# A change to a kernel

A Trainium2 kernel in raw Bass. Each change is traced through the code before it is run; then its result is given, and at the end why.

## The inputs

From the reference program:

~~~python
kernel_name = 'mk_xattn_ffn_d1_seqx_r2_b9cb98'
~~~

The reference program's inputs, by name, type and shape:

~~~text
x: float32 [16, 512, 512]
ctx_1024: float32 [16, 120, 512]
L0_xattn_Wq: float32 [512, 512]
L0_xattn_Wk: float32 [512, 512]
L0_xattn_Wv: float32 [512, 512]
L0_xattn_Wo: float32 [512, 512]
L0_ffn_w_gate: float32 [1536, 512]
L0_ffn_w_up: float32 [1536, 512]
L0_ffn_w_down: float32 [512, 1536]
~~~

## The kernel

This version passes the check below. Parts that the changes do not touch are left out, as marked.

~~~python
import numpy as np
import concourse.bass as bass
from concourse import mybir
from contextlib import ExitStack
FP32 = mybir.dt.float32
FP16 = mybir.dt.float16
I16 = mybir.dt.int16
I32 = mybir.dt.int32
ALU = mybir.AluOpType
ACT = mybir.ActivationFunctionType
AX = mybir.AxisListType
B, S, D, NH, SK, F = 16, 512, 512, 16, 120, 1536
NO = F // 128
NU = 4 * B
NC = 3 * B
QMAX = 32767.0
QS = 4.0
MS = 64.0
SM_SCALE = 1.0 / (float(np.sqrt(32.0)) * QS * QS)
TOP = 16384.0
XS = 1024.0
# ... lines 22 to 30 stand in the diff
    first = sum(n for t, n in KV_STEPS.items() if t < s)
    return range(first, first + KV_STEPS.get(s, 0))
def rotations():
    out = []
    for s in range(-1, NU):
        if s >= 0:
            out.append(("q", s))
        out += [("k", i) for i in kv_at(s) if i % 8 < 4]
    return out
ROTS = rotations()
ROT = {what: n for n, what in enumerate(ROTS)}
def normal_at(s):
    b, c = divmod(s - 13, 4)
    return [4 * b + 2 * c, 4 * b + 2 * c + 1] if 0 <= b < B and c < 2 else []
def w_step(k):
    return 15 + 4 * k
def build(nc, x, ctxt, wq, wk, wv, wo, w_gate, w_up, w_down, cosq, sinq, cosk, sink, eye, out, scr):
    x1_d, g_d, gq_d, up_d, xt_d, wt_d, sr_d = scr
    stack = ExitStack()
    with stack:
        def sem(name):
            return stack.enter_context(nc.semaphore(name))
        def sems(name, n):
            return [sem(f"{name}{i}") for i in range(n)]
        def sbuf(st, name, shape, dt=FP32):
            return st.enter_context(nc.sbuf_tensor(name, shape, dt))
        def sbufs(st, name, n, shape, dt=FP32):
            return [sbuf(st, f"{name}{i}", shape, dt) for i in range(n)]
        PB = stack.enter_context(nc.psum_tensor("banks", [128, 8, 512], FP32))
        bank = [PB[:, i, :] for i in range(8)]
        BQ_, BO_, BP_, BS_ = bank[4], bank[5], bank[6], bank[7]
        id32 = sbuf(stack, "id32", [128, 128])
        amx = sbuf(stack, "amx", [128, 64])
        mv2 = sbuf(stack, "mv2", [128, 64, 2])
        rs2 = sbuf(stack, "rs2", [128, 64])
        gm = sbuf(stack, "gm", [128, 16])
        uns = sbuf(stack, "uns", [128, 32])
        mh = sbuf(stack, "mh", [128, 4])
        W0 = sbuf(stack, "W0", [128, 12288], FP16)
        XA = sbufs(stack, "XA", 2, [128, 4, 512])
        XC = sbuf(stack, "XC", [128, 2, 4, 512], FP16)
        XD = sbufs(stack, "XD", 2, [128, 2, 4, 512], FP16)
        WT0 = W0[:].rearrange("p (t a k o) -> p t a k o", t=NO, a=2, k=4)
        s_id = sem("s_id")
        s_const = sem("s_const")
        s_sel = sem("s_sel")
        s_tab = sem("s_tab")
        s_wld = sems("s_wld", 4)
        s_am = sem("s_am")
        s_at = sem("s_at")
        s_ar = sem("s_ar")
        s_ab = sem("s_ab")
        s_wsc = sem("s_wsc")
        s_whi = sem("s_whi")
# ... lines 85 to 105 left out
        s_vu = sem("s_vu")
# ... lines 107 to 209 left out
        amc = sbuf(st, "amc", [128, 9])
        amr = sbuf(st, "amr", [1, 9])
        cun = sbuf(st, "cun", [128, 4, 4])
        vmx = sbuf(st, "vmx", [128, 4])
        vun = sbuf(st, "vun", [128, 4])
        qsc = sbuf(st, "qsc", [128, 1])
        X, ST = XA[0], XA[1][:].rearrange("p j d -> p (j d)").bitcast(FP16).rearrange("p (a j d) -> p a j d", a=2, j=4)
# ... lines 217 to 263 left out
        ct_banks = PB[:, 0:4, :].rearrange("p j (k t) -> p (j k) t", t=128)[:, :, 0:SK]
        def kv_empty(e, i):
            if i % 8 < 4:
                e.wait_ge(s_qe, ROT["k", i] + 1)
            else:
                e.wait_ge(s_ve, 4 * (i // 8) + i % 8 - 3)
# ... lines 270 to 285 left out
        def sp_x_load(e, b):
            if b:
                e.wait_ge(s_xlo, 2 * b)
            e.dma_start(X[:], x1_rows(b)).then_inc(s_x, 16)
        def sp_x_turn(e, b):
            e.wait_ge(s_xlo, 2 * b + 2)
            if b == 1:
                e.wait_ge(s_wlo, 2)
            if b >= 2:
                e.wait_ge(s_q, 4 * (b - 2) + 4)
            e.dma_start_transpose(XD[b % 2][:].rearrange("p a j (k t) -> p (a j k) t", t=128),
                                  ST.rearrange("p a j d -> p (a j d)")).then_inc(s_xt, 16)
        def sp_recip(e, u):
            b, c = divmod(u, 4)
            e.wait_ge(s_rd, 16 * (b + 1))
            if u >= 2:
                e.wait_ge(s_an, u - 1)
            for g in range(4):
                e.dma_start(RB[u % 2][32 * g:32 * g + 32, :], sr_d[1 + b % 2, 4 * c + g:4 * c + g + 1, :].to_broadcast([32, 512])).then_inc(s_rb[u % 2], 16)
        def sp_attention(e):
            e.dma_start(id32[:], eye).then_inc(s_id, 16)
            sp_ctx_load(e, 0)
            e.dma_start(WLD[0], wk.rearrange("(k p) e -> p k e", p=128)).then_inc(s_wld[0], 16)
            sp_x_load(e, 0)
            for a, t in ((ck, cosk), (sk, sink)):
                e.dma_start(a[:], t).then_inc(s_tab, 16)
            e.dma_start(WLD[1], wq.rearrange("(k p) e -> p k e", p=128)).then_inc(s_wld[1], 16)
            for a, t in ((cq, cosq), (sq, sinq)):
                e.dma_start(a[:], t).then_inc(s_tab, 16)
            e.dma_start(WLD[2], wv.rearrange("(k p) e -> p k e", p=128)).then_inc(s_wld[2], 16)
            sp_ctx_load(e, 1)
            for n in range(4):
                sp_swap(e, n, 4 * SK)
            sp_x_load(e, 1)
            for s in range(NSTEP):
                b, c = divmod(s, 4)
                if c == 3 and 0 <= b - 2 < B:
                    e.wait_ge(s_rc, b - 1)
                    for g in range(4):
                        e.dma_start(sr_d[0, g:16:4, :], RC[32 * g:32 * g + 4, :]).then_inc(s_rg, 16)
                for u in normal_at(s + 1):
                    sp_recip(e, u)
                u = s - 14
                if 0 <= u < NU:
                    if u >= 2:
                        e.wait_ge(s_x1, u - 1)
                    else:
                        e.wait_ge(s_wlo, 4)
                    e.dma_start(XR[u % 2], x1_rows(u // 4)[:, u % 4, :]).then_inc(s_xr[u % 2], 16)
                u = s - 16
                if 0 <= u < NU:
                    e.wait_ge(s_x1, u + 1)
                    e.dma_start(x1_d[u // 4, :, u % 4, :], X1[u % 2]).then_inc(s_x1d[u % 2], 16)
                if c == 3 and 0 <= b - 2 < B:
                    e.wait_ge(s_rg, 64 * (b - 1))
                    e.dma_start(RG[:], sr_d[0].rearrange("r (e f) -> (r e) f", f=64)).then_inc(s_rl, 16)
                if s < NU:
                    sp_swap(e, ROT["q", s], 512)
# ... lines 344 to 357 stand in the diff
                    e.wait_ge(s_rr, 2 * (b - 1))
                    e.dma_start(sr_d[1 + b % 2].rearrange("r (e f) -> (r e) f", f=64), RG[:]).then_inc(s_rd, 16)
                if s == 2 or c == 1 and 2 <= b + 1 < B:
                    sp_x_turn(e, b + 1)
                if c == 2 and 2 <= b + 2 < B:
                    sp_x_load(e, b + 2)
                for k in range(12):
                    if w_step(k) == s:
                        if k == 0:
                            e.wait_ge(s_v, 16)
                        if k >= 2:
                            e.wait_ge(s_wl, k - 1)
                        e.dma_start(w_ld[k % 2], w_source(k)).then_inc(s_ld[k % 2], 16)
                    if w_step(k) + 3 == s:
                        e.wait_ge(s_wl, k + 1)
                        e.dma_start(w_home(k), w_hl).then_inc(s_ws, 16)
                if 62 <= s < 62 + NO:
                    t = s - 62
                    e.wait_ge(s_c1, 48)
                    e.wait_ge(s_ws, 16 * (t + 1))
                    e.dma_start_transpose(WT0[:, t, :, :, :].rearrange("p a k o -> p (a k) o"),
                                          wt_d[0, t].rearrange("o a i -> o (a i)")).then_inc(s_wt0, 16)
                if s == 64:
                    for i in range(2):
                        if i == 0:
                            e.wait_ge(s_xlo, 2 * B)
                        else:
                            e.wait_ge(s_xt, 16 * (B - 1))
                        e.wait_ge(s_x1d[0], 32 * (i + 1))
                        e.wait_ge(s_x1d[1], 32 * (i + 1))
                        e.dma_start(XA[i][:], x1_d[i]).then_inc(s_xl[i], 16)
        def pe_amax(e, n):
            if n == 0:
                e.wait_ge(s_id, 16)
            e.wait_ge(s_am, n + 1)
            e.transpose(PB[0:1, AMAX_BANK[n], 0:128], amc[:, n:n + 1], id32[:]).then_inc(s_at, 1)
        def pe_amax_all(e, n):
            if n == 0:
                e.wait_ge(s_const, NCONST)
            e.wait_ge(s_ar, n + 1)
            e.matmul(PB[:, AMAX_BANK[n], 128 + n:129 + n], ones[:], amr[0:1, n:n + 1], start=True, stop=True).then_inc(s_ab, 1)
        def pe_turn_ctx(e, g):
            e.wait_ge(s_cx, 16 * (g + 1))
            if g == 0:
                e.wait_ge(s_id, 16)
            else:
                e.wait_ge(s_xlo, 2)
            for j in range(4):
                for k in range(4):
                    t = e.transpose(PB[:, j, k * 128:k * 128 + SK], CX[0:SK, j, k * 128:(k + 1) * 128], id32[0:SK, 0:SK])
            t.then_inc(s_tp, 1)
        def pe_turn_x(e, h):
            e.wait_ge(s_ln, 2 * h + 2)
            if h == 0:
                e.wait_ge(s_clo, 1)
            for j in range(2 * h, 2 * h + 2):
                for k in range(4):
                    t = e.transpose(PB[:, j, k * 128:(k + 1) * 128], X[:, j, k * 128:(k + 1) * 128], id32[:])
            t.then_inc(s_tp, 1)
        def pe_kv(e, i, s=-1):
            g, r = divmod(i, 8)
            pk = bank[kv_bank(i)]
            if i >= 2:
                kv_empty(e, i - 2)
# ... lines 422 to 443 left out
        def pe_scores(e, u):
# ... lines 445 to 455 left out
            for g in range(4):
                e.matmul(PB[0:SK, g, :], KR[g0][32 * g:32 * g + 32, c, bb * SK:(bb + 1) * SK], QR[u % 8][32 * g:32 * g + 32, :],
                         start=True, stop=False)
            for g in range(4):
                t = e.matmul(PB[0:SK, g, :], selM[32 * g:32 * g + 32, c, :], MT[32 * g:32 * g + 32, :], start=False, stop=True)
# ... lines 461 to 466 left out
                e.wait_ge(s_qe, ROT["q", u - 1] + 1)
            if c == 0 and b:
                e.wait_ge(s_xt, 16 * b)
            for n, (a, xa) in enumerate(THREE):
                if u == 0 and n == 0:
                    e.wait_ge(s_whi, 2)
                    e.wait_ge(s_xhi, 2)
                elif u == 0:
                    e.wait_ge((s_xlo, s_wlo)[n - 1], 2)
                for k in range(4):
                    t = e.matmul(BQ_.rearrange("p (j t) -> p j t", j=4), WQ[:, a, k, c * 128:(c + 1) * 128],
                                 XT[b % 2][:, xa, :, k, :], start=(n == 0 and k == 0), stop=(n == 2 and k == 3))
            t.then_inc(s_q, 1)
        def pe_largest(e, u):
            b, c = divmod(u, 4)
            g0, bb = divmod(b, 4)
            e.wait_ge(s_radd, ROT["q", u] + 1)
            e.wait_ge(s_radd, ROT["k", 8 * g0 + c] + 1)
            if u >= 5:
                e.wait_ge(s_p, u - 4)
            elif u:
                e.wait_ge(s_mx, u)
            if u == 0:
                e.wait_ge(s_clo, 2)
            for j in range(4):
                for g in range(4):
                    t = e.matmul(PB[:, g, j * SK:(j + 1) * SK], QR[u % 8][32 * g:32 * g + 32, j * 128:(j + 1) * 128],
                                 KR[g0][32 * g:32 * g + 32, c, bb * SK:(bb + 1) * SK], start=True, stop=True)
            t.then_inc(s_sm, 1)
        def pe_turn_largest(e, b):
            e.wait_ge(s_qe, ROT["q", min(NU - 1, 4 * b + 6)] + 1)
            e.wait_ge(s_mx, 4 * b + 4)
            for j in range(4):
                t = e.transpose(BQ_[:, j * 128:(j + 1) * 128], MX[:, j, :, :].rearrange("p g r -> p (g r)"), id32[:])
            t.then_inc(s_mt, 1)
        def pe_output(e, u):
            b, j = divmod(u, 4)
            if u:
                e.wait_ge(s_x1, u)
            else:
                e.wait_ge(s_wlo, 4)
                e.wait_ge(s_vu, 3)
            if j == 0:
                e.wait_ge(s_alo, 4 * b + 4)
            n = 0
            for k in range(4):
                for wa, a in THREE:
                    t = e.matmul(BO_, AH[b % 2][:, a, k, j * 128:(j + 1) * 128], WO[:, wa, k, :],
                                 start=(n == 0), stop=(n == 11))
                    n += 1
            t.then_inc(s_o, 1)
        def pe_values(e, u):
            b, c = divmod(u, 4)
            e.wait_ge(s_p, u + 1)
# ... lines 521 to 529 stand in the diff
                h = 4 * c + g
                t = e.matmul(BP_[32 * g:32 * g + 32, :], V[0:SK, b, h * 32:h * 32 + 32], P[0:SK, g, :], start=True, stop=True)
            t.then_inc(s_pv, 1)
            if c == 0 and b >= 1:
                e.wait_ge(s_rc, b)
            for g in range(4):
                t = e.matmul(BS_[32 * g:32 * g + 32, :], zsel[0:SK, 3 - c:35 - c], P[0:SK, g, :], start=(c == 0), stop=(c == 3))
            t.then_inc(s_sum, 1)
        def pe_attention(e):
            pe_turn_ctx(e, 0)
            for n in (0, 1):
                pe_amax(e, n)
                pe_amax_all(e, n)
            for i in (0, 1, 2):
                pe_kv(e, i)
            pe_turn_x(e, 0)
            pe_amax(e, 2)
            pe_amax_all(e, 2)
            pe_turn_x(e, 1)
            pe_kv(e, 3)
# ... lines 550 to 567 stand in the diff
                    pe_amax(e, amax)
                for i in kv[:1]:
                    pe_kv(e, i, s)
                if 0 <= s - 2 < NU:
                    pe_largest(e, s - 2)
                if amax is not None:
                    pe_amax_all(e, amax)
                if c == 2 and 0 <= b - 1 < B:
                    pe_turn_largest(e, b - 1)
                for i in kv[1:]:
                    pe_kv(e, i, s)
                if 0 <= s - 15 < NU:
                    pe_output(e, s - 15)
                if 0 <= s - 7 < NU:
                    pe_values(e, s - 7)
        def act_split(e, n):
            e.wait_ge(s_wsc, 2 * n + 2)
            if n == 3:
                e.wait_ge(s_k, 16)
            e.activation(wpart[n][:, 0, :, :], WLD[n], ACT.Copy, scale=wsc[:, n, 3:4]).then_inc(s_whi, 1)
        def act_ctx(e, g):
            e.wait_ge(s_cu, 4 * g + 2)
            if g < 2:
                e.wait_ge(s_tp, (1, 4)[g])
                if g:
                    e.wait_ge(s_wlo, 3)
                e.activation(ct_part(g, 0), ct_banks, ACT.Copy, scale=cun[:, g, 1:2]).then_inc(s_chi, 1)
                return
            if g == 2:
                e.wait_ge(s_const, NCONST)
            else:
                e.wait_ge(s_ct, 16)
            e.activation(CS[0:SK, 0, :, :], CX[0:SK], ACT.Copy, scale=cun[0:SK, g, 1:2]).then_inc(s_chi, 1)
        def act_rope_in(e, n):
            if n >= 4:
                before = n - 4 if n < 6 else n - 2
                e.wait_ge(s_rm1, before + 1)
                e.wait_ge(s_qw[n % 2], 32 * (before // 2 + 1))
        def act_kv(e, i):
            g, r = divmod(i, 8)
            if r < 4:
                n = ROT["k", i]
                e.wait_ge(s_k, 4 * g + r + 1)
                e.wait_ge(s_cu, 4 * g + 3)
                act_rope_in(e, n)
                e.activation(qe(n)[:, 0:4 * SK], bank[kv_bank(i)][:, 0:4 * SK], ACT.Copy, scale=cun[:, g, 2:3]).then_inc(s_qe, 1)
            else:
                e.wait_ge(s_v, 4 * g + r - 3)
                e.wait_ge(s_cu, 4 * g + 4)
                e.activation(V[0:SK, 4 * g + r - 4, :], bank[kv_bank(i)][0:SK, :], ACT.Copy, scale=cun[0:SK, g, 3:4]).then_inc(s_ve, 1)
        def act_normal(e, b):
            e.wait_ge(s_lnb, b + 1)
            for j in range(4):
                e.activation(X[:, j, :], X[:, j, :], ACT.Identity, bias=rs1[b % 2][:, 4 + j:5 + j],
                             scale=rs1[b % 2][:, j:j + 1]).then_inc(s_ln, 1)
        def act_x_high(e, b):
            if b == 0:
                for h in range(2):
                    e.wait_ge(s_tp, 2 + h)
                    e.activation(XD[0][:, 0, 2 * h:2 * h + 2, :], PB[:, 2 * h:2 * h + 2, :], ACT.Copy, scale=XS).then_inc(s_xhi, 1)
                return
            e.wait_ge(s_ln, 4 * b + 4)
            if b >= 2:
                e.wait_ge(s_xt, 16 * (b - 1))
            for h in range(2):
                e.activation(ST[:, 0, 2 * h:2 * h + 2, :], X[:, 2 * h:2 * h + 2, :], ACT.Copy, scale=XS).then_inc(s_xhi, 1)
        def act_attention(e):
            act_ctx(e, 0)
            act_split(e, 0)
            act_kv(e, 0)
            act_normal(e, 0)
            act_kv(e, 1)
            act_kv(e, 2)
            act_x_high(e, 0)
            act_split(e, 1)
            act_kv(e, 3)
            for s in range(NSTEP):
                b, c = divmod(s, 4)
                kv = list(kv_at(s))
                u = s - 7
                if 0 <= u < NU:
                    e.wait_ge(s_c1, u + 1)
                    if u:
                        e.wait_ge(s_sum, u)
                    else:
                        e.wait_ge(s_v, 8)
                    e.activation(P[0:SK], PB[0:SK, 0:4, :], ACT.Exp, scale=SM_SCALE).then_inc(s_p, 1)
                if s < NU:
                    n = ROT["q", s]
                    e.wait_ge(s_q, s + 1)
                    if s == 0:
# ... lines 659 to 667 stand in the diff
                for u in normal_at(s):
                    nb, nc_ = divmod(u, 4)
                    e.wait_ge(s_an, u + 1)
                    if nb >= 2:
                        e.wait_ge(s_o, 4 * (nb - 2) + 4)
                    elif u == 0:
                        e.wait_ge(s_v, 16)
                        e.wait_ge(s_ct, 32)
                    e.activation(AH[nb % 2][:, 0, nc_, :], A[:, u % 6, :], ACT.Copy).then_inc(s_ah, 1)
                if c == 2 and 0 <= b - 1 < B:
                    e.wait_ge(s_mt, b)
                    if b >= 2:
                        e.wait_ge(s_c1, 4 * (b - 2) + 4)
# ... lines 681 to 689 stand in the diff
                if s == 2 or c == 1 and 2 <= b + 1 < B:
                    act_x_high(e, b + 1)
                for k in range(12):
                    if w_step(k) + 2 == s:
                        e.wait_ge(s_wx, 2 * k + 2)
                        if k >= 1:
                            e.wait_ge(s_ws, 16 * k)
                        e.activation(w_hl[:, 0, :], w_ld[k % 2], ACT.Copy).then_inc(s_wh, 1)
                u = s - 7
                if 0 <= u < NU:
                    e.wait_ge(s_pv, u + 1)
                    if u >= 6:
                        e.wait_ge(s_alo, u - 5)
                    elif u == 0:
                        e.wait_ge(s_wlo, 1)
                    e.activation(A[:, u % 6, :], BP_, ACT.Copy).then_inc(s_a, 1)
                if c == 2 and 0 <= b - 2 < B:
                    e.wait_ge(s_sum, 4 * (b - 2) + 4)
                    if b >= 3:
                        e.wait_ge(s_rg, 64 * (b - 2))
                    e.activation(RC[:], BS_, ACT.Copy).then_inc(s_rc, 1)
        def dve_amax(e, n):
            e.wait_ge(s_at, n + 1)
            e.tensor_reduce(amr[0:1, n:n + 1], PB[0:1, AMAX_BANK[n], 0:128], AX.X, ALU.max).then_inc(s_ar, 1)
        def dve_ctx_max(e, g):
            e.wait_ge(s_cx, 16 * (g + 1))
            if g == 0:
                e.wait_ge(s_const, NCONST)
            n = AMAX.index(f"ctx{g}")
            e.tensor_reduce(amc[0:SK, n:n + 1], CX[0:SK], AX.XY, ALU.max, apply_absolute_value=True).then_inc(s_am, 1)
        def dve_ctx_unit(e, g):
            n = AMAX.index(f"ctx{g}")
            e.wait_ge(s_ab, n + 1)
            e.tensor_scalar(cun[:, g, 0:1], PB[:, AMAX_BANK[n], 128 + n:129 + n], 1.0 / TOP, 1e-30, ALU.mult, ALU.max).then_inc(s_cu, 1)
            e.wait_ge(s_cu, 4 * g + 1)
            e.reciprocal(cun[:, g, 1:2], cun[:, g, 0:1]).then_inc(s_cu, 1)
        def dve_ctx_low(e, g):
            e.wait_ge(s_chi, g + 1)
            e.wait_ge(s_cu, 4 * g + 2)
            if g < 2:
                e.scalar_tensor_tensor(ct_part(g, 1), ct_banks, cun[:, g, 1:2], ct_part(g, 0), ALU.mult, ALU.subtract).then_inc(s_clo, 1)
                return
            e.scalar_tensor_tensor(CS[0:SK, 1, :, :].rearrange("p j d -> p (j d)"), CX[0:SK].rearrange("p j d -> p (j d)"),
                                   cun[0:SK, g, 1:2], CS[0:SK, 0, :, :].rearrange("p j d -> p (j d)"),
                                   ALU.mult, ALU.subtract).then_inc(s_clo, 1)
        def dve_key_unit(e, g):
            e.wait_ge(s_wsc, 1)
            e.wait_ge(s_cu, 4 * g + 1)
            e.tensor_scalar(cun[:, g, 2:3], cun[:, g, 0:1], wsc[:, 0, 2:3], None, ALU.mult).then_inc(s_cu, 1)
        def dve_value_unit(e, g):
            e.wait_ge(s_wsc, 5)
            e.tensor_scalar(cun[:, g, 3:4], cun[:, g, 0:1], wsc[:, 2, 2:3], None, ALU.mult).then_inc(s_cu, 1)
        def dve_w_max(e, m):
            n = AMAX.index(("wk", "wq", "wv", "wo")[m])
            e.wait_ge(s_wld[m], 16)
            e.tensor_reduce(amc[:, n:n + 1], WLD[m], AX.XY, ALU.max, apply_absolute_value=True).then_inc(s_am, 1)
        def dve_w_unit_of(e, m):
            n = AMAX.index(("wk", "wq", "wv", "wo")[m])
            e.wait_ge(s_ab, n + 1)
            e.tensor_scalar(wsc[:, m, 2:3], PB[:, AMAX_BANK[n], 128 + n:129 + n], 1.0 / TOP, 1e-30, ALU.mult, ALU.max).then_inc(s_wsc, 1)
            e.wait_ge(s_wsc, 2 * m + 1)
            e.reciprocal(wsc[:, m, 3:4], wsc[:, m, 2:3]).then_inc(s_wsc, 1)
        def dve_w_low(e, m):
            e.wait_ge(s_whi, m + 1)
            e.scalar_tensor_tensor(wpart[m][:, 1, :, :].rearrange("p k e -> p (k e)"), WLD[m].rearrange("p k e -> p (k e)"),
                                   wsc[:, m, 3:4], wpart[m][:, 0, :, :].rearrange("p k e -> p (k e)"),
                                   ALU.mult, ALU.subtract).then_inc(s_wlo, 1)
        def dve_rope_add(e, n):
            what, i = ROTS[n]
            e.wait_ge(s_rm2, n + 1)
            if what == "q":
                e.tensor_tensor(QR[i % 8][:], QR[i % 8][:], QW[n % 2][:], ALU.add).then_inc(s_radd, 1)
            else:
                g, r = divmod(i, 8)
                e.tensor_tensor(KR[g][:, r, :], KR[g][:, r, :], QW[n % 2][:, 0:4 * SK], ALU.add).then_inc(s_radd, 1)
        def dve_x_stats(e, b):
# ... lines 766 to 768 left out
            for j in range(4):
                e.bn_stats(st1[b % 2][:, j, :], X[:, j, :]).then_inc(s_lst, 1)
# ... lines 771 to 779 left out
            e.scalar_tensor_tensor(q[:, 4:8], mv1[b % 2][:, :, 0], -1.0, q[:, 0:4], ALU.mult, ALU.mult).then_inc(s_lnb, 1)
        def dve_x_low(e, b):
            for h in range(2):
                e.wait_ge(s_xhi, 2 * b + h + 1)
                if b == 0:
                    e.scalar_tensor_tensor(XD[0][:, 1, 2 * h:2 * h + 2, :], PB[:, 2 * h:2 * h + 2, :], XS,
                                           XD[0][:, 0, 2 * h:2 * h + 2, :], ALU.mult, ALU.subtract).then_inc(s_xlo, 1)
                    continue
                e.scalar_tensor_tensor(ST[:, 1, 2 * h:2 * h + 2, :], X[:, 2 * h:2 * h + 2, :], XS, ST[:, 0, 2 * h:2 * h + 2, :],
                                       ALU.mult, ALU.subtract).then_inc(s_xlo, 1)
        def dve_v_max(e, g):
            e.wait_ge(s_ve, 4 * g + 4)
            e.tensor_reduce(vmx[0:SK, g:g + 1], V[0:SK, 4 * g:4 * g + 4, :], AX.XY, ALU.max, apply_absolute_value=True).then_inc(s_vmx, 1)
        def dve_w_scale(e, k, ld, s_, n, q):
            e.wait_ge(s_, n)
            if k >= 2:
                e.wait_ge(s_wx, 2 * k - 2)
            e.tensor_reduce(q[:, 0:16], v3(ld), AX.X, ALU.max, apply_absolute_value=True).then_inc(s_wv1, 1)
            e.wait_ge(s_wv1, k + 1)
            e.tensor_scalar(q[:, 16:32], q[:, 0:16], 1.0 / 7.0, 1e-12, ALU.mult, ALU.max).then_inc(s_wv2, 1)
            e.wait_ge(s_wv2, 6 * k + 1)
            e.tensor_reduce(q[:, 64:65], q[:, 16:32], AX.X, ALU.max).then_inc(s_wv2, 1)
            e.wait_ge(s_wv2, 6 * k + 2)
            e.tensor_scalar(uns[:, k:k + 1], q[:, 64:65], 1.0 / WTOP, None, ALU.mult).then_inc(s_wv2, 1)
            e.wait_ge(s_wv2, 6 * k + 3)
            e.reciprocal(q[:, 65:66], uns[:, k:k + 1]).then_inc(s_wv2, 1)
            e.wait_ge(s_wv2, 6 * k + 4)
            e.tensor_scalar(q[:, 48:64], q[:, 16:32], q[:, 65:66], None, ALU.mult).then_inc(s_wv2, 1)
            e.reciprocal(q[:, 32:48], q[:, 16:32]).then_inc(s_wv2, 1)
            e.wait_ge(s_wv2, 6 * k + 6)
        def dve_w_levels(e, k, ld, li, inv, scl):
            if k >= 1:
                e.wait_ge(s_wx, 2 * k)
            e.tensor_tensor(v3(li), v3(ld), bc(inv), ALU.mult).then_inc(s_wx, 1)
            e.wait_ge(s_wx, 2 * k + 1)
            e.tensor_tensor(v3(ld), v3(li), bc(scl), ALU.mult).then_inc(s_wx, 1)
        def dve_attention(e):
            e.wait_ge(s_id, 16)
            e.tensor_reduce(m4[:], id32[:].rearrange("p (g r) -> p r g", g=4)[:, 0:4, :], AX.X, ALU.max).then_inc(s_sel, 1)
            e.wait_ge(s_sel, 1)
            e.tensor_scalar(selM[:], m4[:].unsqueeze(2).to_broadcast([128, 4, SK]), -MS, None, ALU.mult).then_inc(s_sel, 1)
            dve_ctx_max(e, 0)
            dve_amax(e, 0)
            dve_ctx_unit(e, 0)
            dve_w_max(e, 0)
            dve_amax(e, 1)
            dve_w_unit_of(e, 0)
            dve_key_unit(e, 0)
            dve_ctx_low(e, 0)
            dve_w_low(e, 0)
            dve_x_stats(e, 0)
            dve_x_shift(e, 0)
            dve_w_max(e, 1)
            dve_amax(e, 2)
# ... lines 834 to 856 stand in the diff
                if 0 <= u < NU:
                    ob, j = divmod(u, 4)
                    e.wait_ge(s_o, u + 1)
                    e.wait_ge(s_xr[u % 2], 16 * (u // 2 + 1))
                    if u >= 2:
                        e.wait_ge(s_x1d[u % 2], 16 * (u // 2))
                        e.wait_ge(s_st2, 3 * (u - 2) + 3)
# ... lines 864 to 869 stand in the diff
                    dve_rope_add(e, ROT["q", s - 1])
                    for i in kv_at(s - 1):
                        if i % 8 < 4:
                            dve_rope_add(e, ROT["k", i])
                for u in normal_at(s):
                    e.wait_ge(s_rb[u % 2], 64 * (u // 2 + 1))
                    e.wait_ge(s_a, u + 1)
                    e.tensor_tensor(A[:, u % 6, :], A[:, u % 6, :], RB[u % 2][:], ALU.mult).then_inc(s_an, 1)
                u = s - 16
                if 0 <= u < NU:
                    ob, j = divmod(u, 4)
                    e.wait_ge(s_x1, u + 1)
                    if j == 0 and ob:
                        e.wait_ge(s_mv2, ob)
                    e.bn_stats(st2[:, j, :], X1[u % 2]).then_inc(s_st2, 1)
                    e.tensor_reduce(xmx[:, u:u + 1], X1[u % 2], AX.X, ALU.max).then_inc(s_st2, 1)
                    e.tensor_reduce(xmn[:, u:u + 1], X1[u % 2], AX.X, ALU.min).then_inc(s_st2, 1)
                    if j == 3:
                        e.wait_ge(s_st2, 3 * u + 1)
# ... lines 889 to 896 stand in the diff
                    e.wait_ge(s_sm, u + 1)
                    if u == 0:
                        e.wait_ge(s_const, NCONST)
                    if mc == 0 and mb:
# ... lines 901 to 930 stand in the diff
                    if b == 2:
                        e.wait_ge(s_vu, 2)
                    e.reciprocal(RG[:], RG[:]).then_inc(s_rr, 1)
                    e.wait_ge(s_rr, 2 * (b - 2) + 1)
                    e.tensor_scalar(RG[:], RG[:], vun[:, 1:2], None, ALU.mult).then_inc(s_rr, 1)
                if c == 0 and 2 <= b + 1 < B:
                    dve_x_shift(e, b + 1)
                if s == 2 or c == 1 and 2 <= b + 1 < B:
                    dve_x_low(e, b + 1)
                if c == 3 and 2 <= b + 2 < B:
                    dve_x_stats(e, b + 2)
                for k in range(12):
                    if w_step(k) + 1 == s:
                        q = w_sc[k % 2]
                        dve_w_scale(e, k, w_ld[k % 2], s_ld[k % 2], 16 * (k // 2 + 1), q)
                        dve_w_levels(e, k, w_ld[k % 2], w_li, q[:, 32:48], q[:, 48:64])
                if s in (68, 69):
                    dve_normal(e, s - 68)
            e.wait_ge(s_rs2, 2 * B)
            e.tensor_tensor(xmx[:], xmx[:], mv2[:, :, 0], ALU.subtract).then_inc(s_da, 1)
            e.tensor_tensor(xmn[:], mv2[:, :, 0], xmn[:], ALU.subtract).then_inc(s_da, 1)
            e.wait_ge(s_da, 2)
            e.tensor_tensor(xmx[:], xmx[:], xmn[:], ALU.max).then_inc(s_da, 1)
            e.wait_ge(s_da, 3)
            e.tensor_tensor(amx[:], xmx[:], rs2[:], ALU.mult).then_inc(s_da, 1)
            e.wait_ge(s_da, 4)
            e.tensor_reduce(gm[:, 14:15], amx[:], AX.X, ALU.max).then_inc(s_g, 1)
            e.wait_ge(s_ga, 1)
            e.tensor_scalar(gm[:, 0:1], gm[:, 15:16], 1.0 / QMAX, 1e-12, ALU.mult, ALU.max).then_inc(s_g, 1)
            e.wait_ge(s_g, 2)
            e.reciprocal(gm[:, 1:2], gm[:, 0:1]).then_inc(s_g, 1)
            e.wait_ge(s_x1d[0], 16 * (NU // 2))
            e.wait_ge(s_x1d[1], 16 * (NU // 2))
            e.tensor_scalar(uns[:, 0:12], uns[:, 0:12], gm[:, 0:1], None, ALU.mult).then_inc(s_g, 1)
        def pool_rope_cosine(e, n):
            what, i = ROTS[n]
            if what == "q":
                v, to, cc = (lambda a: a[:]), QR[i % 8][:], cq[:]
            else:
                v = lambda a: a[:, 0:4 * SK].rearrange("p (b s) -> p b s", b=4)
                to = KR[i // 8][:, i % 8, :].rearrange("p (b s) -> p b s", b=4)
                cc = ck[:].unsqueeze(1).to_broadcast([128, 4, SK])
            e.wait_ge(s_qe, n + 1)
            if n == 0:
                e.wait_ge(s_tab, 64)
            if what == "q" and i >= 8:
                e.wait_ge(s_c1, i - 7)
            e.tensor_tensor(to, v(qe(n)), cc, ALU.mult).then_inc(s_rm1, 1)
        def pool_rope_sine(e, n):
            what, i = ROTS[n]
            if what == "q":
                v, ss = (lambda a: a[:]), sq[:]
            else:
# ... lines 984 to 994 left out
        def pool_attention(e):
            e.memset(amc[:], 0.0).then_inc(s_const, 1)
            e.memset(ones[:], 1.0).then_inc(s_const, 1)
            e.memset(mh[:], -0.5).then_inc(s_const, 1)
            e.memset(vmx[:], 0.0).then_inc(s_const, 1)
# ... lines 1000 to 1177 left out
        def dve_job(e, t):
# ... lines 1179 to 1184 left out
            elif k is None:
                q = dsc[:, m, :]
                e.wait_ge(s_jld[t % 3], n)
                e.tensor_reduce(q[:, 0:16], v3(j_ld[t % 3]), AX.X, ALU.max, apply_absolute_value=True).then_inc(s_ds, 1)
# ... lines 1189 to 1192 left out
                if m == ND - 1:
                    e.wait_ge(s_ds, 3 * ND)
                    e.tensor_reduce(gm[:, 12:13], dsc[:, :, 16:32], AX.XY, ALU.max).then_inc(s_dun, 1)
# ... lines 1196 to 1206 left out
        def dve_gate(e):
            e.wait_ge(s_g, 4)
            dve_levels(e, 0)
            for i in range(B):
                if i + 1 < B:
                    dve_levels(e, i + 1)
                for m in range(3 * i, 3 * i + 3):
                    e.wait_ge(s_ev, 4 * m + 4)
                    e.tensor_reduce(amx[:, m:m + 1], flat(OB[m % 3][:]), AX.X, ALU.max, apply_absolute_value=True).then_inc(s_gr, 1)
# ... lines 1216 to 1220 left out
            e.tensor_reduce(gm[:, 14:15], amx[:, 0:NC], AX.X, ALU.max).then_inc(s_g, 1)
# ... lines 1222 to 1317 left out
        def dve_gated(e, m):
# ... lines 1319 to 1324 left out
            e.tensor_reduce(amg[:, m:m + 1], GS[m % 2][:], AX.X, ALU.max, apply_absolute_value=True).then_inc(s_gsm, 1)
        def dve_up(e):
            for i in range(B):
                for ot in range(NO):
# ... lines 1329 to 1335 left out
                    if r == 3 and m < NC - 1:
                        e.wait_ge(s_ev, 4 * n + 4)
                        e.tensor_reduce(amu[:, m:m + 1], flat(ob[:]), AX.X, ALU.max, apply_absolute_value=True).then_inc(s_ur, 1)
                        e.wait_ge(s_pr, m + 1)
                        e.tensor_reduce(amf[:, 4 * m:4 * m + 4], PR[:], AX.X, ALU.max, apply_absolute_value=True).then_inc(s_prm, 1)
                    if m == NC - 1:
                        e.wait_ge(s_ev, 4 * n + r + 1)
                        e.tensor_reduce(amu[:, m + r:m + r + 1], ob[:, r, :], AX.X, ALU.max, apply_absolute_value=True).then_inc(s_ur, 1)
# ... lines 1344 to 1347 left out
                        e.tensor_reduce(amf[:, 4 * m + r:4 * m + r + 1], PR[:, r, :], AX.X, ALU.max, apply_absolute_value=True).then_inc(s_prm, 1)
            e.wait_ge(s_gsm, NC)
            e.tensor_reduce(amf[:, 193:194], amg[:], AX.X, ALU.max).then_inc(s_g, 1)
            e.wait_ge(s_ur, NC + 3)
            e.tensor_reduce(amf[:, 192:193], amu[:, 0:NC + 3], AX.X, ALU.max).then_inc(s_g, 1)
# ... lines 1353 to 1425 left out
        def look_dve(e, m, w=2048):
# ... lines 1427 to 1435 left out
            e.tensor_reduce(amx[:, m:m + 1], GSc[:, 0:w], AX.X, ALU.max, apply_absolute_value=True).then_inc(s_lv, 1)
# ... lines 1437 to 1563 left out
        def dve_down(e):
# ... lines 1565 to 1568 left out
            e.tensor_reduce(ux[:, 192:193], ux[:, 0:192], AX.X, ALU.max).then_inc(s_cand, 1)
# ... lines 1570 to 1577 left out
            e.tensor_reduce(ms[:, 0:3], um[:], AX.X, ALU.add).then_inc(s_cand, 1)
# ... lines 1579 to 1581 left out
            e.tensor_reduce(uc[:, 0, :], ux[:, 0:192].rearrange("p (c r) -> p c r", r=4), AX.X, ALU.max).then_inc(s_cand, 1)
# ... lines 1583 to 1586 left out
            e.tensor_reduce(ms[:, 3:6], uc[:, 1, :].rearrange("p (a b) -> p a b", a=3), AX.X, ALU.add).then_inc(s_cand, 1)
# ... lines 1588 to 1593 left out
            e.tensor_reduce(gm[:, 14:15], amx[:, 0:NC], AX.X, ALU.max).then_inc(s_g, 1)
# ... lines 1595 to 1686 left out
~~~

## The check

Each version is built for the chip and then run in the instruction-level simulator with its race detector on. The run must end, and the outputs must be finite and agree with the reference within bounds. A version can fail by a data race, a semaphore race, a deadlock, NaN or inf, wrong values, a read of memory that it has not written, or a refusal by the build. The simulator fills memory that was never written with NaN and refuses most reads of bytes that still belong to an earlier tile.

## Change 1, to the kernel above

~~~diff
--- before.py
+++ after.py
@@ -22,9 +22,9 @@
 WTOP = 2340.0
 THREE = ((0, 0), (0, 1), (1, 0))
 NSTEP = NU + 16
-KV_STEPS = {-1: 4, 1: 3, 2: 4, 3: 3, 4: 3, 5: 3, 6: 3, 7: 3, 8: 3, 9: 3}
-AMAX = ("ctx0", "wk", "wq", "wv", "ctx1", "ctx2", "ctx3", "wo", "v")
-AMAX_BANK = (7, 7, 7, 7, 7, 7, 7, 5, 5)
+KV_STEPS = {-1: 4, 2: 2, 3: 3, 4: 3, 5: 4, 6: 3, 7: 4, 8: 4, 9: 5}
+AMAX = ("ctx0", "wk", "wq", "wv", "ctx1", "ctx2", "ctx3", "v", "wo")
+AMAX_BANK = (7, 7, 7, 7, 6, 7, 7, 5, 5)
 NW, ND, NJ = 36, 12, 36
 NCONST = 8
 def kv_at(s):
@@ -344,14 +344,14 @@
                 for i in kv_at(s):
                     if i % 8 < 4:
                         sp_swap(e, ROT["k", i], 4 * SK)
-                if s == 1:
+                if s == 2:
                     sp_ctx_load(e, 2)
-                if s == 3:
+                if s == 4:
                     sp_ctx_turn(e, 2)
                     sp_ctx_load(e, 3)
                 if s == 6:
                     sp_ctx_turn(e, 3)
-                if s == 8:
+                if s == 9:
                     e.wait_ge(s_v, 12)
                     e.dma_start(WLD[3], wo.rearrange("(k p) e -> p k e", p=128)).then_inc(s_wld[3], 16)
                 if c == 3 and 0 <= b - 2 < B:
@@ -521,9 +521,9 @@
             if u:
                 e.wait_ge(s_a, u)
             else:
-                kv_empty(e, 25)
+                kv_empty(e, 21)
             if u in (1, 2):
-                kv_empty(e, (27, 31)[u - 1])
+                kv_empty(e, (25, 31)[u - 1])
             if c == 0:
                 e.wait_ge(s_ve, b + 1)
             for g in range(4):
@@ -550,18 +550,18 @@
             for s in range(NSTEP):
                 b, c = divmod(s, 4)
                 kv = list(kv_at(s))
-                amax = {2: 5, 5: 6, 10: 7, 11: 8}.get(s)
+                amax = {4: 5, 6: 6, 11: 7, 12: 8}.get(s)
                 if 0 <= s - 7 < NU:
                     pe_scores(e, s - 7)
                 if s < NU:
                     pe_queries(e, s)
-                if s == 0:
-                    pe_amax(e, 3)
-                    pe_amax_all(e, 3)
                 if s == 1:
                     pe_turn_ctx(e, 1)
-                    pe_amax(e, 4)
-                    pe_amax_all(e, 4)
+                    kv_empty(e, 3)
+                    for n in (3, 4):
+                        pe_amax(e, n)
+                    for n in (3, 4):
+                        pe_amax_all(e, n)
                 if amax is not None:
                     if amax == 7:
                         kv_empty(e, 31)
@@ -659,9 +659,8 @@
                         e.wait_ge(s_qsc, 1)
                     act_rope_in(e, n)
                     e.activation(QE[n % 2][:], BQ_, ACT.Copy, scale=qsc[:]).then_inc(s_qe, 1)
-                if s == 0:
+                if s == 1:
                     act_split(e, 2)
-                if s == 1:
                     act_ctx(e, 1)
                 for i in kv[:1]:
                     act_kv(e, i)
@@ -681,9 +680,9 @@
                     e.activation(MT[:], BQ_, ACT.Copy, scale=1.0 / MS).then_inc(s_mte, 1)
                 for i in kv[1:]:
                     act_kv(e, i)
-                if s in (2, 5):
-                    act_ctx(e, {2: 2, 5: 3}[s])
-                if s == 10:
+                if s in (4, 6):
+                    act_ctx(e, {4: 2, 6: 3}[s])
+                if s == 12:
                     act_split(e, 3)
                 if s == 1 or c == 0 and 2 <= b + 1 < B:
                     act_normal(e, b + 1)
@@ -834,23 +833,20 @@
             dve_w_unit_of(e, 1)
             e.wait_ge(s_wsc, 3)
             e.tensor_scalar(qsc[:], wsc[:, 1, 2:3], 1.0 / XS, None, ALU.mult).then_inc(s_qsc, 1)
-            dve_rope_add(e, 0)
             dve_x_low(e, 0)
             dve_w_low(e, 1)
+            dve_w_max(e, 2)
+            dve_rope_add(e, 0)
             dve_rope_add(e, 1)
-            dve_w_max(e, 2)
+            dve_ctx_max(e, 1)
             dve_amax(e, 3)
+            dve_amax(e, 4)
             dve_w_unit_of(e, 2)
             dve_value_unit(e, 0)
-            dve_rope_add(e, 2)
-            dve_ctx_max(e, 1)
-            dve_amax(e, 4)
             dve_ctx_unit(e, 1)
             dve_key_unit(e, 1)
             dve_value_unit(e, 1)
-            dve_w_low(e, 2)
-            dve_ctx_low(e, 1)
-            dve_rope_add(e, 3)
+            dve_rope_add(e, 2)
             for s in range(NSTEP):
                 b, c = divmod(s, 4)
                 u = s - 16
@@ -864,6 +860,8 @@
                     e.scalar_tensor_tensor(X1[u % 2], BO_, vun[:, 2:3], XR[u % 2], ALU.mult, ALU.add).then_inc(s_x1, 1)
                 if s == 0:
                     dve_x_stats(e, 1)
+                    dve_w_low(e, 2)
+                    dve_rope_add(e, 3)
                 if s == 1:
                     dve_x_shift(e, 1)
                 if 1 <= s <= NU:
@@ -889,8 +887,8 @@
                         for i in range(4):
                             t = e.bn_aggr(mv2[:, 4 * ob + i, :], st2[:, i, :])
                         t.then_inc(s_mv2, 1)
-                if s in (2, 5, 10, 11):
-                    dve_amax(e, {2: 5, 5: 6, 10: 7, 11: 8}[s])
+                if s in (4, 6, 11, 12):
+                    dve_amax(e, {4: 5, 6: 6, 11: 7, 12: 8}[s])
                 u = s - 2
                 if 0 <= u < NU:
                     mb, mc = divmod(u, 4)
@@ -901,30 +899,33 @@
                         e.wait_ge(s_mt, mb)
                     e.tensor_reduce(MX[:, :, :, mc].rearrange("p j g -> p g j"),
                                     PB[:, 0:4, 0:4 * SK].rearrange("p g (j s) -> p g j s", j=4), AX.X, ALU.max).then_inc(s_mx, 1)
-                if s in (1, 4):
-                    dve_ctx_max(e, {1: 2, 4: 3}[s])
-                if s in (2, 5):
-                    g = {2: 2, 5: 3}[s]
+                if s == 1:
+                    dve_ctx_low(e, 1)
+                if s in (3, 5):
+                    dve_ctx_max(e, {3: 2, 5: 3}[s])
+                if s in (4, 6):
+                    g = {4: 2, 6: 3}[s]
                     dve_ctx_unit(e, g)
                     dve_key_unit(e, g)
                     dve_value_unit(e, g)
                     dve_ctx_low(e, g)
-                if s in (3, 5, 8):
-                    dve_v_max(e, {3: 0, 5: 1, 8: 2}[s])
-                if s == 9:
-                    dve_w_max(e, 3)
+                if s in (4, 6, 9):
+                    dve_v_max(e, {4: 0, 6: 1, 9: 2}[s])
                 if s == 10:
-                    dve_w_unit_of(e, 3)
                     dve_v_max(e, 3)
                     e.wait_ge(s_vmx, 4)
-                    e.tensor_reduce(amc[:, 8:9], vmx[:], AX.X, ALU.max).then_inc(s_am, 1)
+                    e.tensor_reduce(amc[:, 7:8], vmx[:], AX.X, ALU.max).then_inc(s_am, 1)
                 if s == 11:
-                    e.wait_ge(s_ab, 9)
-                    e.tensor_scalar(vun[:, 0:1], PB[:, AMAX_BANK[8], 136:137], 1.0 / TOP, 1e-30, ALU.mult, ALU.max).then_inc(s_vu, 1)
+                    dve_w_max(e, 3)
+                    e.wait_ge(s_ab, 8)
+                    e.tensor_scalar(vun[:, 0:1], PB[:, AMAX_BANK[7], 135:136], 1.0 / TOP, 1e-30, ALU.mult, ALU.max).then_inc(s_vu, 1)
                     e.wait_ge(s_vu, 1)
                     e.reciprocal(vun[:, 1:2], vun[:, 0:1]).then_inc(s_vu, 1)
+                if s == 12:
+                    dve_w_unit_of(e, 3)
                     e.wait_ge(s_wsc, 7)
                     e.tensor_scalar(vun[:, 2:3], vun[:, 0:1], wsc[:, 3, 2:3], None, ALU.mult).then_inc(s_vu, 1)
+                if s == 13:
                     dve_w_low(e, 3)
                 if c == 3 and 0 <= b - 2 < B:
                     e.wait_ge(s_rl, 16 * (b - 1))
~~~

### Trace

1. The diff, hunk by hunk.
 - Constants: `KV_STEPS` is redistributed. `AMAX` swaps "wo" and "v". `AMAX_BANK` puts ctx1 (n=4) in bank 6.
 - SP: ctx loads and turns, and the `wo` load, shift by a step.
 - PE values: `kv_empty` arguments become 21, 25, 31.
 - PE loop: amax 5..8 move to steps 4, 6, 11, 12. Amax 3 and 4 are paired in step 1 behind `kv_empty(e, 3)`.
 - ACT: split(2) moves to step 1, ctx 2/3 to steps 4/6, split(3) to step 12.
 - DVE prologue: w_max(2), ctx_max(1), amax 3/4 and the rope adds are reordered. w_low(2) goes to step 0 and ctx_low(1) to step 1.
 - DVE loop: ctx, v_max, v maximum (column 7), w_max(3) at 11, w_unit_of(3) at 12, w_low(3) at 13.

2. Do the kv counts cover all 32? 4+2+3+3+4+3+4+4+5 = 32. The lists are -1: 0-3; 2: 4,5; 3: 6-8; 4: 9-11; 5: 12-15; 6: 16-18; 7: 19-22; 8: 23-26; 9: 27-31. `ROTS` follows: k0..k3 are 0..3, q0 is 4, q1 is 5, q2 is 6, q3 is 7, k8 is 8, last key k27 is 25. The consumers in the step loops index through `ROT`, except DVE's `dve_rope_add(e, 3)` in step 0; it and the prologue use the numbers 0 to 3 directly, and these are still k0..k3. DVE adds q(s-1) and then the keys of step s-1, which is the same order. Counts close.

3. `kv_empty` in values. At u=0 (step 7) the newest kv is 22 and the newest odd is 21. At u=1 (step 8) the newest is 26, odd 25. At u=2 (step 9) it is 31. The old numbers 25, 27, 31 fit the same odd rule with old newest 25, 28, 31. `kv_bank` and the middle of `pe_kv` are left out, so the guard on kv 23 reusing bank 6 after values(0) cannot be read.

4. Does the step 0/1 reordering deadlock? DVE's prologue amax(3) needs `s_at` 4 from PE step 1. PE reaches it after queries(1) (needs q0 evacuated, ACT step 0, which needs `s_rm1` 1), turn_ctx(1) (`s_cx` 32, `s_xlo` 2) and `s_qe` 4. The `s_xlo` increments of x_low(0) precede amax(3) on DVE. w_low(2) in step 0 waits `s_whi` 3 from ACT step 1, after q1, which needs `s_rm1` 2 and swap 1. act_ctx(1) waits `s_wlo` 3 from that w_low, and ctx_low(1) in DVE step 1 waits `s_chi` 2. No cycle appears in the printed lines.

5. Do `s_cu` values still mean the same? ctx0 gives 1,2, key 3, value 4; ctx1 gives 5,6,7,8. value_unit(0) still precedes ctx_unit(1). Yes. `s_wsc`: 1-2 wk, 3-4 wq, 5-6 wv, 7-8 wo, unchanged.

6. Banks for amax 3 and 4. The transpose for 3 goes to bank 7; its `s_am` 4 comes after w_unit_of(1) read bank 7. The transpose for 4 goes to bank 6 while DVE may reduce bank 7, so they stay apart. `pe_amax_all(3)` waits `s_ar` 4, and `pe_amax_all(4)` waits `s_ar` 5. w_unit_of(2) then reads bank 7 and ctx_unit(1) bank 6. The next bank 7 transpose, n=5, waits `s_am` 6 from ctx_max(2) in DVE step 3, behind both reads. These close.

7. Groups 2 and 3. ctx_max(2) in step 3 gives `s_am` 6; PE step 4 transposes, DVE step 4 reduces, PE sends the broadcast, and DVE and ACT scale. SP step 4 first does swaps for k9-k11, whose ACT copies precede act_ctx(2), then turns. ctx_max(3) in step 5 is `s_am` 7. Key 16 (step 6) and key 24 (step 8) come after turns 2 and 3 on SP. v_max for groups 0..3 at steps 4, 6, 9, 10 needs kv 7, 15, 23, 31, issued in steps 3, 5, 8, 9. Fine.

8. The last two maxima. `s_am` 8 is v (step 10, column 7), and `s_am` 9 is `dve_w_max(e, 3)` in step 11, column 8. The broadcast columns are 128+7=135 and 136, matching `PB[:, AMAX_BANK[7], 135:136]`. The numbers agree and both use bank 5.

9. Question: is the bank 5 read of the v maximum finished before PE writes bank 5 again? DVE step 11 runs `dve_amax(7)`, the `s_mx` 10 reduce, then `dve_w_max(e, 3)` with `.then_inc(s_am, 1)` to 9, and only then `e.wait_ge(s_ab, 8)` and `e.tensor_scalar(vun[:, 0:1], PB[:, AMAX_BANK[7], 135:136], ...)`. PE step 12 runs scores(5), queries(12), then `pe_amax(8)`: `e.wait_ge(s_am, n + 1)` is 9, and the transpose writes `PB[0:1, 5, 0:128]`. `s_am` 9 fires before the tensor_scalar starts, so that wait does not cover the read. In the old order w_unit_of(3) read bank 5 in step 10 before the v reduce raised `s_am` 9.

10. Could another PE wait cover it? The read's own signal is `s_vu` 1; the printed PE wait on `s_vu` is in `pe_output` at u=0, step 15. values(4) waits `s_p` 5, `s_a` 4 and `s_rc` 1. queries(12) waits for q11's evacuation and `s_xt` 48, from x_low(3) in DVE step 9. The interior of `pe_scores` is left out; the DVE reduce it must respect before reusing banks 0-3 is `s_mx` 10, earlier in step 11 than the read. `kv_empty(e, 31)` applies only to amax 7. Nothing printed orders the pair.

11. Are the bytes disjoint? Yes: columns 0-127 on partition 0 against column 135 on all partitions. By the Trainium skill's PSUM page, a TensorE write and a VectorE read in one bank and quadrant collide even at disjoint columns, so guarding must be by bank and quadrant. Both touch bank 5, quadrant 0. The timing is close too: when PE is parked on `s_am` 9, that increment releases the transpose while DVE goes straight to the read, `s_ab` 8 being already met by PE program order.

12. `pe_amax_all(8)` waits `s_ar` 9 from DVE step 12, after the read, so column 136 is ordered. vun column 2 waits `s_wsc` 7, and `s_vu` 3 arrives in step 12, before step 15. split(3) at ACT step 12 waits `s_wsc` 8, and w_low(3) follows at 13. These raise no further fault.

13. Weighing: counts, indices and wait cycles close where printed. The remaining fault is the unordered bank 5 pair, transpose 8 against the vun read, a PSUM bank conflict that should be reported as a race. Unread interiors of `pe_scores` and `pe_kv` leave some doubt.

Verdict before the run: it fails with a data race (chance of passing: 17 in 100).

### Result

The version failed with a data race.

~~~text
PsumBankConflict: PSUM bank conflict (core 0): PE WRITE(banks) and the earlier DVE READ(banks) both use PSUM bank 5, partitions 0-31, and nothing orders them: the earlier instruction is DVE instruction #135 and engine PE is only synchronized with DVE instructions through #134.
Prior Instruction I-7133 : DVE TensorScalarPtr wait:S[s_ab]>=8 out=[dt.float32@vun_set:[[4, 128], [1, 1]]] in=[dt.float32@banks_set+2695:[[4096, 128], [1, 1]], 0.00006103515625, 0.000000000000000000000000000001] op0=AluOpType.mult reverse0=False op1=AluOpType.max reverse1=False apply_transpose=False is_tensor_scalar_addr=False is_scalar_tensor_tensor=False is_tensor_tensor_scan=False negate_second_output=False  update:S[s_vu]++1
Current Instruction I-13766 :  PE Matmult wait:S[s_am]>=9 out=[dt.float32@banks_set+2560:[[4096, 1], [1, 128]]] in=[dt.float32@id32_set:[[128, 128], [1, 128]], dt.float32@amc_set+8:[[9, 128], [1, 1]]] start_tensor_calc=True stop_tensor_calc=True is_transpose=True tile_size=(128, 32) tile_position=(0, 0)  update:S[s_at]++1
~~~

## Trying a fix

Step 9 found it: `PE Matmult` with `S[s_am]>=9` is transpose 8. The earlier DVE `TensorScalarPtr` with `S[s_ab]>=8` reads element 2695 = 5·512 + 135, in bank 5. `dve_w_max(e, 3)` raises `s_am` to 9 too early, so it has to follow that read.

~~~diff
--- before.py
+++ after.py
@@ -917,9 +917,9 @@
                     e.tensor_reduce(amc[:, 7:8], vmx[:], AX.X, ALU.max).then_inc(s_am, 1)
                 if s == 11:
-                    dve_w_max(e, 3)
                     e.wait_ge(s_ab, 8)
                     e.tensor_scalar(vun[:, 0:1], PB[:, AMAX_BANK[7], 135:136], 1.0 / TOP, 1e-30, ALU.mult, ALU.max).then_inc(s_vu, 1)
                     e.wait_ge(s_vu, 1)
                     e.reciprocal(vun[:, 1:2], vun[:, 0:1]).then_inc(s_vu, 1)
+                    dve_w_max(e, 3)
                 if s == 12:
                     dve_w_unit_of(e, 3)
~~~

DVE passes `e.wait_ge(s_vu, 1)` before `dve_w_max(e, 3)`, so `s_am` 9 implies that the bank 5 read has completed. `s_ab` 8 comes from PE step 11, which needs `s_am` 8 and `s_ar` 8 but not 9, so no cycle arises. All counts stay the same. The main doubt is a hidden later fault: `dve_w_low(e, 3)` now runs in step 13, and aliases of `WLD[3]` stand in left-out lines. Chance of passing: 80 in 100.

The patched version passed the check.

The pass confirms that ordering `dve_w_max(e, 3)` after the `vun` read is enough; the patched version was not run on a chip. The patch cures the fault. It gives up the overlap of the `wo` maximum with the wait for `s_ab` 8, and keeps the rest of the change. A PE wait on `s_vu` before `pe_amax(e, 8)` is another place to mend. The forecast's doubt about aliases of `WLD[3]` was a guess at left-out lines.

## Why change 1 failed

The deciding rule is the PSUM page's of the Trainium skill: a TensorE write and a VectorE read of one bank and quadrant collide even at disjoint columns. In the starting kernel `dve_w_unit_of(e, 3)` read bank 5 in step 10 before the v reduce raised `s_am` to 9, so that increment covered the read.

That page reports error 1004 and wrong read data when they overlap. A chip is therefore exposed too, whenever the released transpose meets the read; this version on a chip is not run.

The trace in hindsight. The forecast before the run was right. Step 9 decided it and step 11 supplied the bank and quadrant rule. The message's "#134" against "#135" settles step 10's doubt whether the unprinted inside of `pe_scores` held a covering wait: it did not. Step 3 rested on the left-out `kv_bank` and middle of `pe_kv` and rightly stayed open. The patched version passed with these lines unchanged, which settles that doubt for the checker, as it does the deadlock question of step 4. Step 1 is false in one detail: it says that the context turns shift by a step, but only `sp_ctx_turn(e, 2)` moves, from step 3 to step 4, while `sp_ctx_turn(e, 3)` stays at `s == 6`. The verdict does not rest on it.

To carry over. When producers that share one counting semaphore and one PSUM bank are reordered, check for each PE write that its own wait, or another wait ahead of it on PE, implies that the VectorE and ScalarE accesses before it to that bank and quadrant have completed, even where the columns differ.
